# A change to a kernel

A Trainium2 kernel in raw Bass. Each change is traced through the code before it is run; then its result is given, and at the end why.

## The inputs

The reference program's inputs, by name, type and shape:

~~~text
L0_attn_x: float32 [2, 1024, 128]
L0_attn_Wq: float32 [1024, 128]
L0_attn_Wk: float32 [1024, 128]
L0_attn_Wv: float32 [1024, 128]
L0_attn_Wo: float32 [128, 1024]
L0_ffn_weight: float32 [128, 128]
L0_ffn_bias: float32 [128]
L0_ffn_delta_w: float32 [128, 4]
L0_ffn_delta_act: float32 [1]
L1_attn_W_qkv: float32 [128, 384]
L1_attn_b_qkv: float32 [384]
L1_attn_W_proj: float32 [128, 128]
L1_attn_b_proj: float32 [128]
L1_ffn_gate_w: float32 [16, 128]
L1_ffn_Wg: float32 [16, 512, 128]
L1_ffn_Wu: float32 [16, 512, 128]
L1_ffn_Wd: float32 [16, 128, 512]
L1_ffn_Sg: float32 [256, 128]
L1_ffn_Su: float32 [256, 128]
L1_ffn_Sd: float32 [128, 256]
~~~

## The kernel

This version passes the check below. Parts that the changes do not touch are left out, as marked.

~~~python
from contextlib import ExitStack
import numpy as np
import concourse.bass as bass
from concourse import mybir
P = 128
ALU = mybir.AluOpType
ACT = mybir.ActivationFunctionType
AX = mybir.AxisListType.X
F32 = mybir.dt.float32
F32R = mybir.dt.float32r
BF16 = mybir.dt.bfloat16
I32 = mybir.dt.int32
F16 = mybir.dt.float16
HOST_BF16 = mybir.dt.np(BF16)
BATCH, SEQ, D = 2, 1024, 128
TOK = BATCH * SEQ
NT = TOK // P
BT = SEQ // P
BANK = 512
# ... lines 20 to 29 left out
class Chain:
    def __init__(self, eng, sem):
        self.eng, self.sem, self.n = eng, sem, 0
    def __call__(self, ins):
        ins.then_inc(self.sem, 1)
        self.n += 1
        self.eng.wait_ge(self.sem, self.n)
class NormSems:
    def __init__(self, sem, name, by_vector=()):
        (self.stats, self.moments, self.dev, self.rdev, self.shift, self.normed, self.normed_v, self.turned,
         self.xt) = (sem(name + "_" + x) for x in (
             "stats moments dev rdev shift normed normed_v turned xt").split())
        self.by_vector = by_vector
    def wait_normed(self, eng, k, count=4):
        mine = [q for q in range(k + 1) if (q in self.by_vector) == (k in self.by_vector)]
        eng.wait_ge(self.normed_v if k in self.by_vector else self.normed, 4 * len(mine) - 4 + count)
# ... lines 46 to 50 left out
def norm_stats(dve, g, s, k, source=None):
    for t in quarter(k):
        of = g.X[:, t, :] if source is None else source[:, (t % 4) * D:(t % 4 + 1) * D]
# ... lines 54 to 61 left out
def norm_inverse(dve, g, s, k):
# ... lines 63 to 66 left out
    dve.scalar_tensor_tensor(out=g.shift[:, of], in0=g.moments[:, of, 0], scalar=-1.0, in1=g.rdev[:, of],
                             op0=ALU.mult, op1=ALU.mult).then_inc(s.shift, 1)
def norm_apply(act, g, s, k, out):
    act.wait_ge(s.shift, k + 1)
    for t in quarter(k):
        act.activation(out[:, t, 0:D], g.X[:, t, :], ACT.Identity, bias=g.shift[:, t:t + 1],
                       scale=g.rdev[:, t:t + 1]).then_inc(s.normed, 1)
def norm_apply_vector(dve, g, s, k, out):
    for t in quarter(k):
        dve.tensor_scalar(out[:, t, 0:D], g.X[:, t, :], g.moments[:, t, 0:1], g.rdev[:, t:t + 1],
                          ALU.subtract, ALU.mult).then_inc(s.normed_v, 1)
# ... lines 78 to 86 left out
def quantize_begin(dve, chain, src, dst, small, nblk, factor):
# ... lines 88 to 91 left out
    chain(dve.scalar_tensor_tensor(out=scale, in0=scale, scalar=0.25, in1=factor, op0=ALU.mult, op1=ALU.mult))
    chain(dve.reciprocal(rscale, scale))
    chain(dve.tensor_tensor(by_block(dst), by_block(src), bcast(rscale.unsqueeze(2), [P, nblk, BLK]), ALU.mult))
    chain(dve.tensor_scalar(dst, dst, FP4_MAX, -FP4_MAX, ALU.min, ALU.max))
def quantize_steps(dve, chain, dst, tmp):
    chain(dve.tensor_scalar(tmp.bitcast(I32), dst.bitcast(I32), EXP_BITS, None, ALU.bitwise_and))
    chain(dve.tensor_scalar(tmp, tmp, 1.0, 1.5 * 2.0 ** 22, ALU.max, ALU.mult))
def quantize_round(dve, chain, dst, tmp):
    chain(dve.tensor_tensor(dst, dst, tmp, ALU.add))
    chain(dve.tensor_tensor(dst, dst, tmp, ALU.subtract))
def quantize_scale(dve, dst, small, first, end):
    nblk = end - first
    d3 = by_block(dst)[:, first:end, :]
    return dve.tensor_tensor(d3, d3, bcast(small[:, 1, first:end].unsqueeze(2), [P, nblk, BLK]), ALU.mult)
class QuantFfn:
    def __init__(self, g, sem, name, after, norm_by_vector, next_banks):
        self.g, self.after, self.next_banks = g, after, next_banks
        self.norm, self.next = NormSems(sem, name + "n", norm_by_vector), NormSems(sem, name + "o", (3,))
        (self.chained, self.quanted, self.turned, self.yt, self.mapped, self.updated) = (
            sem(name + "_" + x) for x in "chained quanted turned yt mapped updated".split())
        self.chain = None
    def flat(self, k):
        return self.g.X[:, 4 * k:4 * k + 4, :].rearrange("p t d -> p (t d)")
# ... lines 115 to 136 left out
    def turn(self, pe, k):
# ... lines 138 to 141 left out
        for j in range(4):
            at = (k % 2 * 4 + j) * P
            mm = pe.transpose(g.ps[4 + k % 2][:, j * P:(j + 1) * P], g.YN[k // 2][:, at:at + P], g.ident[:, :])
# ... lines 145 to 149 left out
    def map(self, pe, k):
        g = self.g
        pe.wait_ge(self.yt, k + 1)
        for j in range(4):
            at = k * BANK + j * P
            mm = pe.matmul(g.ps[6 + k % 2][:, j * D:(j + 1) * D], g.XT[:, at:at + P], g.WQT[:, :], start=False, stop=True,
# ... lines 156 to 173 left out
E1 = 16
# ... lines 175 to 184 left out
DIAGS = [[at for J, at, q, w in u if q == P * J] for u in PIECES]
# ... lines 186 to 196 left out
ROWS = 32
SLOTS = NU
def wait(eng, sem, value):
    if not (isinstance(value, int) and value <= 0):
        eng.wait_ge(sem, value)
def stage_front(nc, g, sem):
    f1, f2 = QuantFfn(g, sem, "ffn0", g.XN, (), 4), QuantFfn(g, sem, "ffn1", g.XNS, (1,), 0)
    y = Shared()
    (y.small, y.ident, y.x0, y.x1, y.consts, y.factors, y.bias, y.chained, y.wq, y.turned, y.wqt, y.logits, y.table) = (
        sem("st_" + x) for x in "small ident x0 x1 consts factors bias chained wq turned wqt logits table".split())
    z = Shared()
    (z.w, z.ones, z.pooled, z.projected, z.query, z.key, z.value, z.scored, z.clamped, z.exped, z.masked,
     z.multiplied, z.taken, z.summedA, z.summedB, z.totalled, z.copied, z.spread, z.inverted, z.kept,
     z.broad, z.scaled, z.wo, z.summed, z.added) = (
        sem("at0_" + x) for x in (
        "w ones pooled projected query key value scored clamped exped masked multiplied taken summedA summedB "
        "totalled copied spread inverted kept broad scaled wo summed added").split())
    with ExitStack() as tmp:
# ... lines 215 to 219 left out
        K, Q = sb("K", [P, 2, SEQ]), sb("Q", [P, 2, SEQ])
        V = sb("V", [P, 2, BT, P])
# ... lines 222 to 228 left out
        S = [g.psum[:, 2 * k * BANK:2 * (k + 1) * BANK].rearrange("p (h n) -> p h n", h=2) for k in range(2)]
# ... lines 230 to 234 left out
        last = 2 * PAIRS - 1
# ... lines 236 to 240 left out
        def heads_out(p, b, at=0, end=SEQ):
            if isinstance(p, int):
                return OT[:, p, b * SEQ + at:b * SEQ + end]
            return OT[:, bass.ds(p, 1), b * SEQ + at:b * SEQ + end].rearrange("p o n -> p (o n)")
        def span(body):
            def run(eng):
                body(0, True)
                with eng.Fori(1, PAIRS - 1) as p:
# ... lines 249 to 254 left out
        def unit_done(eng, s, u):
            if DIAGS[u]:
                eng.wait_ge(z.masked, MASKED[NU] * s + MASKED[u] + 1)
            else:
                eng.wait_ge(z.exped, NU * s + u + 1)
        def add_up(eng, s, b, u, h, done):
            if u == 0:
                wait(eng, z.totalled, s - 1)
            if ADDS[u]:
                unit_done(eng, s, u)
            for k, (to, w, first, second) in enumerate(ADDS[u]):
                into = ACC[b][:, h, to:to + w]
                if second is None:
                    if h == 1:
                        eng.sem_inc(z.pooled, 1)
                    eng.tensor_copy(into, PR[first[0]][:, h, first[1]:first[1] + w]).then_inc(done, 1)
                    continue
                if first is None:
                    wait(eng, done, ADDED[NU] * s + ADDED[u] + k)
# ... lines 274 to 276 left out
                eng.tensor_tensor(into, old, PR[second[0]][:, h, second[1]:second[1] + w], ALU.add).then_inc(done, 1)
        with nc.Block() as block:
            @block.sync
            def _(sp):
# ... lines 281 to 289 left out
                def broadcast(s):
# ... lines 291 to 293 left out
                    wait(sp, z.scaled, s)
# ... lines 295 to 305 left out
                for b, loaded in enumerate((y.x0, y.x1)):
                    sp.dma_start(g.X[:, b * BT:(b + 1) * BT, :], g.i["L0_attn_x"][b].rearrange("(t p) d -> p t d", p=P)
# ... lines 308 to 318 left out
            def _(pool):
                def mask(s, u):
# ... lines 321 to 324 left out
                    for at in DIAGS[u][0:1] if even else DIAGS[u]:
                        blocks = v[:, at // P::2 if even else 4, :]
# ... lines 327 to 339 left out
            def _(act):
# ... lines 341 to 366 left out
                def first_copies(first, end):
                    for k in range(first, end):
                        act.wait_ge(z.projected, k + 1)
                        half = slice(k % 2 * BANK, (k % 2 + 1) * BANK)
                        into, done = ((Q[:, 0, half], z.query), (K[:, 0, half], z.key),
                                      (V[:, 0, 4 * (k % 2):4 * (k % 2) + 4, :].rearrange("p t f -> p (t f)"), z.value))[k // 2]
                        act.activation(into, J[k % 2], ACT.Copy).then_inc(done, 1)
# ... lines 374 to 460 left out
            def _(dve):
# ... lines 462 to 478 left out
                def scale(s, b, p):
                    dve.wait_ge(z.broad, 32 * s + 32)
                    dve.wait_ge(z.taken, 2 * s + 2)
                    dve.tensor_tensor(heads_out(p, b), heads_out(p, b), RB[:, :], ALU.mult).then_inc(z.scaled, 1)
# ... lines 483 to 521 left out
                dve.tensor_scalar(g.WQT[:, :], g.ps[7][:, 0:D], 0.5, None, ALU.mult).then_inc(y.wqt, 1)
# ... lines 523 to 574 left out
            def _(pe):
                def project(s, b, k):
# ... lines 577 to 585 left out
                    at = b * SEQ + k % 2 * BANK
                    if k < 4:
                        mm = pe.matmul(J[k % 2], W[:, k // 2, :], g.XT[:, at:at + BANK], start=True, stop=True)
                    else:
                        for t in range(4):
                            mm = pe.matmul(J[k % 2][:, t * P:(t + 1) * P], g.XT[:, at + t * P:at + (t + 1) * P],
                                           W[:, 2, :], start=True, stop=True)
                    mm.then_inc(z.projected, 1)
                def scores(s, b, u):
# ... lines 595 to 598 left out
                    for j, at, q, w in PIECES[u]:
                        for h in range(2):
                            mm = pe.matmul(S[(b + u) % 2][:, h, at:at + w], K[row[h], b, j * P:(j + 1) * P],
                                           Q[row[h], b, q:q + w], start=True, stop=True)
                    mm.then_inc(z.scored, 1)
                def multiply(s, b, u):
# ... lines 605 to 609 left out
                    for j, at, q, w in PIECES[u]:
                        for h in range(2):
                            mm = pe.matmul(O[row[h], q:q + w], V[:, b, j, row[h]], PR[u][:, h, at:at + w],
                                           start=(u < 2), stop=(u >= NU - 2), skip_group_check=True)
                    mm.then_inc(z.multiplied, 1)
                def totals(s, b, value):
# ... lines 616 to 618 left out
                    for h in range(2):
                        for j in range(2):
                            at = (2 * h + j) * ROWS
                            mm = pe.matmul(J[0][at:at + ROWS, :], g.ones[:, 0:ROWS], ACC[b][:, h, j * BANK:(j + 1) * BANK],
# ... lines 623 to 645 left out
                def out(b, first, end):
# ... lines 647 to 650 left out
                    for p in range(first, end):
                        pe.wait_ge(z.scaled, 2 * p + b + 1)
# ... lines 653 to 657 left out
                def logits(k):
# ... lines 659 to 662 left out
                    for t in quarter(k):
                        mm = pe.matmul(g.ps[2][:, t * E1:(t + 1) * E1], g.XT[:, t * P:(t + 1) * P], g.gate[:, :],
# ... lines 665 to 726 left out
                    logits(k)
                for k in (2, 3):
                    f2.next_turn(pe, k)
                for k in (2, 3):
                    logits(k)
CAP = TOK * 2 // E1
INNER = 4 * D
SHARED = 2 * D
ROW = D + E1
NCH = P // E1
CW = TOK // NCH
HALF = INNER // 2
KB = INNER // P
SEARCH_STEPS, DIGIT = 15, 2
TRIES = 2 ** DIGIT - 1
A16 = 16
DEEP = 4
QUARTERS = 4
PART = E1 // QUARTERS
def stage_experts(nc, g, sem, n, final, prepared):
    s = NormSems(sem, n + "n")
    z = Shared()
    (z.logits, z.shift, z.e_shift, z.exped, z.softmaxed, z.permuted, z.turned2, z.chain,
     z.counted, z.totalled, z.stepped, z.ranked, z.rankmm, z.posturned, z.onehot, z.listed,
     z.listcopied, z.stored, z.sharedg, z.sharedu, z.sharedgelu, z.shareducopy, z.sharedh, z.shareddown,
     z.sharedhalf, z.inited, z.doubled, z.xturned, z.xgt, z.wcopied, z.gu, z.gelued, z.hidden, z.down,
     z.scaled, z.compared) = (
        sem(n + "_" + x) for x in (
        "logits shift e_shift exped softmaxed permuted turned2 chain counted totalled "
        "stepped ranked rankmm posturned onehot listed listcopied stored sharedg sharedu "
        "sharedgelu shareducopy sharedh shareddown sharedhalf inited doubled xturned xgt wcopied gu "
        "gelued hidden down scaled compared").split())
    lanes, onehot_from, ahead, first_ahead = 2, 3, 8, 6
    z.weights = [sem(f"{n}_weights{b}") for b in range(DEEP)]
    z.gathered = [sem(f"{n}_gathered{b}") for b in range(ahead)]
    z.spread, z.indexed = sem(f"{n}_spread"), sem(f"{n}_indexed")
    z.spared = [sem(f"{n}_spared{k}") for k in range(4)]
# ... lines 764 to 769 stand in the diff
    def lane(e):
        return e % lanes
    def landed(e):
        return 32 * sum(1 for x in range(e + 1) if lane(x) == lane(e))
    with ExitStack() as tmp:
        def sb(name, shape, dt=F32):
            return tmp.enter_context(nc.sbuf_tensor(f"{n}_{name}", shape, dt))
        XNS, same, lower, units, moves, iota, tokid, SGU, SD = (
            g.XNS, g.same, g.lower, g.units, g.moves, g.iota, g.tokid, g.SGU, g.SD)
        twice = sb("twice", [P, P])
        LG, MX, SM = sb("LG", [P, NT, E1]), sb("MX", [P, NT]), sb("SM", [P, NT])
        SC = sb("SC", [P, 2, E1 * NCH])
        S2, junk, zeros = sb("S2", [P, CW]), sb("junk", [P, TRIES, CW]), sb("zeros", [P, CW])
        gt, eq, pre, pre_eq = (sb(x, [P, CW]) for x in ("gt", "eq", "pre", "pre_eq"))
        cand, cx, xx = sb("cand", [P, TRIES], I32), sb("cx", [P, TRIES], I32), sb("xx", [P, 1], I32)
        enough, digit = sb("enough", [P, TRIES]), sb("digit", [P, 1])
        cnt, cnt2 = sb("cnt", [P, TRIES], BF16), sb("cnt2", [P, 2], BF16)
        POS = sb("POS", [P, 2, E1, NCH], I32)
        PA, PB = sb("PA", [P, 2, E1, NCH], I32), sb("PB", [P, 2, E1, NCH], I32)
        FA, FB = (sb(x, [P, 2, QUARTERS, NCH, PART], F16) for x in ("FA", "FB"))
        OA, OB = (sb(x, [P, 2, QUARTERS, NCH, A16 * PART], F16) for x in ("OA", "OB"))
        LS = sb("LS", [A16 * PART, QUARTERS, PART, A16], F16)
        IDX, IDXF = sb("IDX", [P, E1, 2], I32), sb("IDXF", [P, 2])
        MASK = sb("MASK", [P, 2, TOK])
        SG = sb("SG", [P, 4, 2, BANK])
        LAST = SG[:, :, :, :].rearrange("p k j (t d) -> p (k j t) d", d=D)[:, 0:NT, :]
        SU = g.XN[:, :, :].rearrange("p (k t) d -> p k (t d)", k=2)
        WE = sb("WE", [P, DEEP, 2 * INNER + KB * D])
        XG = sb("XG", [P, ahead, 2, ROW])
        XGT = sb("XGT", [P, 2, CAP])
        WT = sb("WT", [P, DEEP, 2])
        GL, H = sb("GL", [P, 2, BANK]), sb("H", [P, 2, KB, CAP])
        EO = sb("EO", [P, DEEP, 2, D])
        ps = g.ps
        c = g.i
        def reload(eng, k):
# ... lines 806 to 811 stand in the diff
            def _(sp):
                for e in range(DEEP):
                    sp.dma_start(WE[:, e, :], c["c_We"][e]).then_inc(z.weights[e], 16)
                sp.wait_ge(z.softmaxed, 1)
                sp.dma_start(rows_dram.rearrange("(p t) r -> p t r", p=P), XNS[:, :, :]).then_inc(z.stored, 16)
                sp.wait_ge(z.chain, 1)
                sp.dma_start(sums[1].rearrange("(p t) d -> p t d", p=P), bcast(zeros[:, 0:D].unsqueeze(1), [P, NT, D])
                             ).then_inc(z.inited, 16)
                sp.wait_ge(z.sharedhalf, 4)
                sp.dma_start(sums[0].rearrange("(p t) d -> p t d", p=P), g.XB[:, :, :]).then_inc(z.inited, 16)
                for e in range(DEEP, E1):
                    sp.wait_ge(z.down, e - DEEP + 1)
                    sp.dma_start(WE[:, e % DEEP, :], c["c_We"][e]).then_inc(z.weights[e % DEEP], 16)
                sp.wait_ge(z.scattered[1], landed(E1 - 3))
                for k in range(4):
                    sp.dma_start(LAST[:, 4 * k:4 * k + 4, :], sums[1].rearrange("(p t) d -> p t d", p=P)[:, 4 * k:4 * k + 4, :]
                                 ).then_inc(z.reloaded[k], 16)
                sp.wait_ge(z.scattered[0], landed(E1 - 2))
                for k in (0, 2):
                    reload(sp, k)
                if final is not None:
                    for k in range(4):
                        sp.wait_ge(z.copied2 if k % 2 else z.copied, k // 2 + 1)
                        sp.dma_start(final.rearrange("b s d -> (b s) d").rearrange("(t p) d -> p t d", p=P)[:, 4 * k:4 * k + 4, :],
                                     g.XN[:, 4 * k:4 * k + 4, :]).then_inc(z.written, 16)
                    sp.wait_ge(z.written, 64)
            @block.gpsimd
            def _(pool):
                def gath(e):
                    if e % PART == 0:
                        pool.wait_ge(z.indexed, e // PART + 1)
                    for k in range(2):
                        pool.indirect_dma_start(XG[:, e % ahead, k, :], None, rows_dram,
                                                bass.IndirectOffsetOnAxis(ap=IDX[:, e, k:k + 1], axis=0)).then_inc(z.gathered[e % ahead], 16)
                for o in range(8):
                    k, j = o // 2, o % 2
                    pool.wait_ge(z.shareducopy, k + 1)
                    pool.wait_ge(z.stepped, o + 5)
                    pool.tensor_tensor(SG[:, k, j, :], SG[:, k, j, :], SU[:, k % 2, j * BANK:(j + 1) * BANK], ALU.mult).then_inc(z.sharedh, 1)
                pool.wait_ge(z.stored, 16)
                def scatter(e):
                    pool.wait_ge(z.scaled, 2 * e + 2)
                    wait(pool, z.scattered[lane(e)], landed(e) - 32)
                    for k in range(2):
                        pool.indirect_dma_start(sums[lane(e)], bass.IndirectOffsetOnAxis(ap=IDX[:, e, k:k + 1], axis=0),
                                                EO[:, e % DEEP, k, :], None, compute_op=ALU.add).then_inc(z.scattered[lane(e)], 16)
                for e in range(first_ahead):
                    if e == DEEP:
                        pool.wait_ge(z.xturned, 2)
                    gath(e)
                pool.wait_ge(z.inited, 16 * lanes)
                scatter(0)
                for e in range(first_ahead, ahead):
                    gath(e)
                for e in range(1, E1 - 1):
                    scatter(e)
                    if e + ahead - 1 < E1:
# ... lines 869 to 874 stand in the diff
                    norm_deviation(act, g, s)
                    turn_scalar(act, g.XT, s.turned, s.xt, ps[0:2])
                act.wait_ge(z.shift, 1)
                act.activation(LG[:, :, :], LG[:, :, :], ACT.Exp).then_inc(z.exped, 1)
                act.activation(twice[:, :], g.ident[:, :], ACT.Copy, scale=2.0).then_inc(z.doubled, 1)
                for k in range(4):
                    act.wait_ge(z.sharedg, k + 1)
                    act.activation(SG[:, k, :, :].rearrange("p j n -> p (j n)"), g.psum[:, 4 * BANK:6 * BANK],
                                   ACT.Gelu).then_inc(z.sharedgelu, 1)
                    act.wait_ge(z.sharedu, k + 1)
                    wait(act, z.sharedh, 2 * (k - 1))
                    act.activation(SU[:, k % 2, :], g.psum[:, 6 * BANK:8 * BANK], ACT.Copy).then_inc(z.shareducopy, 1)
                for k in range(4):
                    act.wait_ge(z.shareddown, k + 1)
                    act.activation(g.XB[:, 4 * k:4 * k + 4, :].rearrange("p t d -> p (t d)"), ps[k % 2], ACT.Copy,
                                   scale=0.5).then_inc(z.sharedhalf, 1)
                def expert(e):
                    for h in range(2):
                        if h == (e == 0) and e + 1 < E1:
                            act.wait_ge(z.xturned, e + 2)
                            act.activation(XGT[:, (e + 1) % 2, :], ps[2 + (e + 1) % 2][:, 0:CAP], ACT.Copy).then_inc(z.xgt, 1)
                        act.wait_ge(z.gu, 2 * e + h + 1)
                        wait(act, z.hidden, 2 * e + h - 1)
                        act.activation(GL[:, h, :], ps[4 + h][:, :], ACT.Gelu).then_inc(z.gelued, 1)
                act.wait_ge(z.xturned, 1)
                act.activation(XGT[:, 0, :], ps[2][:, 0:CAP], ACT.Copy).then_inc(z.xgt, 1)
                for e in range(E1):
                    expert(e)
                if final is None:
                    act.activation(MX[:, 0:1], g.eps[:, 0:1], ACT.Sqrt).then_inc(z.table, 1)
                act.wait_ge(z.scattered[0], landed(E1 - 2))
                for k in (1, 3):
                    reload(act, k)
                if final is not None:
                    for k in (0, 2):
                        act.wait_ge(z.resummed, k + 1)
                        act.activation(g.XN[:, 4 * k:4 * k + 4, :].rearrange("p t d -> p (t d)"), ps[4 + k], ACT.Copy
                                       ).then_inc(z.copied, 1)
                else:
                    for k in range(4):
                        act.wait_ge(s.stats, 4 * k + 4)
                        act.activation(g.X[:, 4 * k:4 * k + 4, :].rearrange("p t d -> p (t d)"), ps[4 + k], ACT.Copy
# ... lines 917 to 919 left out
            def _(dve):
# ... lines 921 to 929 left out
                lg = ps[2][:, 0:NT * E1].rearrange("p (t e) -> p t e", e=E1)
                ch(dve.tensor_reduce(MX[:, :], lg, AX, ALU.max))
                dve.tensor_tensor(LG[:, :, :], lg, bcast(MX[:, :].unsqueeze(2), [P, NT, E1]), ALU.subtract).then_inc(z.shift, 1)
                dve.wait_ge(z.exped, 1)
                ch(dve.tensor_reduce(SM[:, :], LG[:, :, :], AX, ALU.add))
                ch(dve.reciprocal(SM[:, :], SM[:, :]))
                dve.tensor_tensor(SC[:, :, :].rearrange("p q (e c) -> p c q e", c=NCH),
                                  LG[:, :, :].rearrange("p (c q) e -> p c q e", q=2),
                                  bcast(SM[:, :].rearrange("p (c q) -> p c q", q=2).unsqueeze(3), [P, NCH, 2, E1]),
                                  ALU.mult).then_inc(z.permuted, 1)
                dve.tensor_tensor(XNS[:, :, D:ROW], LG[:, :, :], bcast(SM[:, :].unsqueeze(2), [P, NT, E1]),
                                  ALU.mult).then_inc(z.softmaxed, 1)
                dve.wait_ge(z.turned2, 1)
                ch(dve.tensor_copy(S2[:, :], ps[3][:, 0:CW]))
                for i in range(SEARCH_STEPS):
                    dve.wait_ge(z.stepped, i + 1)
                    for k in range(TRIES):
                        last = dve.tensor_scalar(junk[:, k, :], S2[:, :], cand[:, k:k + 1].bitcast(F32), 0.0, ALU.is_ge,
                                                 ALU.add, accum_out=cnt[:, k:k + 1])
# ... lines 949 to 951 left out
                    dve.tensor_scalar(enough[:, :], ps[3][:, 256:256 + TRIES], float(CAP), 0.0, ALU.is_ge, ALU.add,
                                      accum_out=digit[:, :]).then_inc(z.ranked, 1)
                    dve.wait_ge(z.ranked, 3 * i + 2)
                    dve.tensor_scalar(xx[:, :], digit[:, :], units[:, i:i + 1], None, ALU.mult).then_inc(z.ranked, 1)
# ... lines 956 to 959 left out
                dve.tensor_scalar(gt[:, :], S2[:, :], thr, 0.0, ALU.is_gt, ALU.add, accum_out=cnt2[:, 0:1]).then_inc(z.compared, 1)
                dve.tensor_scalar(eq[:, :], S2[:, :], thr, 0.0, ALU.is_equal, ALU.add, accum_out=cnt2[:, 1:2]).then_inc(z.compared, 1)
                dve.wait_ge(z.compared, 2)
                dve.tensor_tensor_scan(pre[:, :], gt[:, :], zeros[:, :], 0.0, ALU.add, ALU.add).then_inc(z.onehot, 1)
                ch(dve.tensor_tensor_scan(pre_eq[:, :], eq[:, :], zeros[:, :], 0.0, ALU.add, ALU.add))
                dve.wait_ge(z.onehot, 1)
                dve.wait_ge(z.rankmm, 1)
                dve.scalar_tensor_tensor(out=pre[:, :], in0=pre[:, :], scalar=ps[3][:, 257:258], in1=gt[:, :],
                                         op0=ALU.add, op1=ALU.mult).then_inc(z.onehot, 1)
                ch(dve.scalar_tensor_tensor(out=pre_eq[:, :], in0=pre_eq[:, :], scalar=ps[3][:, 258:259], in1=eq[:, :],
                                            op0=ALU.add, op1=ALU.mult))
                dve.wait_ge(z.onehot, 2)
                dve.scalar_tensor_tensor(out=pre[:, :], in0=pre[:, :], scalar=-1.0, in1=pre_eq[:, :],
                                         op0=ALU.add, op1=ALU.add).then_inc(z.onehot, 1)
                dve.wait_ge(z.posturned, 1)
                flat = "p q e c -> p (q e c)"
                def list_out(f):
                    dve.wait_ge(z.listed, f + 1)
                    dve.tensor_tensor(LS[:, f, :, :], lists[f].rearrange("a (b e) -> a e b", e=PART),
                                      bcast(g.own[0:A16 * PART, :].unsqueeze(2), [A16 * PART, PART, A16]), ALU.mult).then_inc(z.listcopied, 1)
# ... lines 980 to 996 left out
                for f in range(QUARTERS):
                    if f == 1:
                        places(slice(PART, E1))
# ... lines 1000 to 1005 left out
                    for q in range(2):
                        dve.tensor_tensor(OA[:, q, f, :, :].rearrange(of, e=PART), bcast(FA[:, q, f, :, :].unsqueeze(2), wide), spread, ALU.is_equal)
                        ch(dve.tensor_tensor(OB[:, q, f, :, :].rearrange(of, e=PART), bcast(FB[:, q, f, :, :].unsqueeze(2), wide), spread, ALU.is_equal))
                        dve.tensor_tensor(OB[:, q, f, :, :], OB[:, q, f, :, :], tokid[:, q, :, :], ALU.mult).then_inc(z.onehot, 1)
                        if f > 1 and q == 0:
                            list_out(f - 1)
                    if f > 1:
                        index(f - 1)
                list_out(QUARTERS - 1)
                def expert(e):
                    dve.wait_ge(z.gathered[e % ahead], 32 * (e // ahead) + 32)
                    wait(dve, z.scaled, 2 * (e - DEEP + 1))
                    dve.tensor_scalar(WT[:, e % DEEP, :], XG[:, e % ahead, :, D + e:D + e + 1].rearrange("p k o -> p (k o)"), 0.5, None,
                                      ALU.mult).then_inc(z.wcopied, 1)
                    for h in range(2):
                        dve.wait_ge(z.gelued, 2 * e + h + 1)
                        wait(dve, z.down, e - 1)
                        dve.tensor_tensor(H[:, e % 2, 2 * h:2 * h + 2, :].rearrange("p k c -> p (k c)"), GL[:, h, :],
                                          ps[6 + h][:, :], ALU.mult).then_inc(z.hidden, 1)
                        if e == 0 and h == 0:
                            index(QUARTERS - 1)
                        if e and h == 0:
                            rows_out(e - 1)
                def rows_out(d):
                    dve.wait_ge(z.down, d + 1)
                    if d >= DEEP:
                        dve.wait_ge(z.scattered[lane(d - DEEP)], landed(d - DEEP))
                    dve.wait_ge(z.wcopied, d + 1)
                    for k in range(2):
                        dve.tensor_scalar(EO[:, d % DEEP, k, :], ps[d % 2][:, k * D:(k + 1) * D], WT[:, d % DEEP, k:k + 1],
                                          None, ALU.mult).then_inc(z.scaled, 1)
                def mask(piece):
                    half, k = piece % 4, piece // 4
                    if piece == 0:
                        dve.wait_ge(z.indexed, QUARTERS)
                        dve.tensor_copy(IDXF[:, :], IDX[:, E1 - 1, :]).then_inc(z.masked, 1)
                        dve.wait_ge(z.masked, 1)
                    dve.tensor_scalar(MASK[:, k, half * BANK:(half + 1) * BANK], g.token[:, half * BANK:(half + 1) * BANK],
                                      IDXF[:, k:k + 1], None, ALU.is_equal).then_inc(z.masked, 1)
                for e in range(E1):
# ... lines 1046 to 1052 stand in the diff
                        dve.tensor_copy(g.XN[:, 4 * k:4 * k + 4, :].rearrange("p t d -> p (t d)"), ps[4 + k]).then_inc(z.copied2, 1)
                else:
                    for k in range(4):
                        dve.wait_ge(z.resummed, k + 1)
                        norm_stats(dve, g, s, k, ps[4 + k])
                        if k:
                            norm_inverse(dve, g, s, k - 1)
                    norm_inverse(dve, g, s, 3)
            @block.tensor
            def _(pe):
                if not prepared:
                    turn_tensor(pe, g, XNS[:, :, 0:D], s.normed, s.turned, s.xt, ps[0:2])
                    for t in range(NT):
                        pe.wait_ge(s.xt, t // 4 + 1)
                        mm = pe.matmul(ps[2][:, t * E1:(t + 1) * E1], g.XT[:, t * P:(t + 1) * P], g.gate[:, :],
                                       start=True, stop=True)
                    mm.then_inc(z.logits, 1)
                pe.wait_ge(z.permuted, 1)
                for q in range(2):
                    mm = pe.transpose(ps[3][:, q * P:(q + 1) * P],
                                      SC[:, q, :], g.ident[:, :])
                mm.then_inc(z.turned2, 1)
                def shared_in(o):
                    k, j = o // 4, o % 4
                    if j == 0:
                        wait(pe, z.sharedgelu, k)
                    if j == 2:
                        wait(pe, z.shareducopy, k)
                    mm = pe.matmul(ps[4 + j][:, :], SGU[:, j * P:(j + 1) * P], g.XT[:, k * BANK:(k + 1) * BANK],
                                   start=True, stop=True)
                    if j % 2:
                        mm.then_inc(z.sharedu if j == 3 else z.sharedg, 1)
                def shared_x(k):
                    wait(pe, z.sharedhalf, k - 1)
                    pe.matmul(ps[k % 2][:, :], twice[:, :], g.X[:, 4 * k:4 * k + 4, :].rearrange("p t d -> p (t d)"),
                              start=True, stop=False, skip_group_check=True)
                def shared_down(k, first, end):
                    if first == 0:
# ... lines 1091 to 1142 left out
                    for k in range(2):
                        mm = pe.transpose(ps[2 + e % 2][:, k * P:(k + 1) * P], XG[:, e % ahead, k, 0:D], g.ident[:, :])
                    mm.then_inc(z.xturned, 1)
                def expert(e):
                    if 0 < e < E1 - 1:
                        turn(e + 1)
                    pe.wait_ge(z.weights[e % DEEP], 16 * (e // DEEP) + 16)
                    pe.wait_ge(z.xgt, e + 1)
                    for h in range(2):
                        wait(pe, z.gelued, 2 * (e - 1) + h + 1)
                        wait(pe, z.hidden, 2 * (e - 1) + h + 1)
                        for m in range(2):
                            for j in range(2):
                                at = m * INNER + (2 * h + j) * P
                                mm = pe.matmul(ps[4 + 2 * m + h][:, j * CAP:(j + 1) * CAP], WE[:, e % DEEP, at:at + P],
                                               XGT[:, e % 2, :], start=True, stop=True)
                        mm.then_inc(z.gu, 1)
                        if e == 0 and h == 0:
                            list_in(QUARTERS - 1)
                            turn(1)
                        if e and h == 0:
                            down(e - 1)
                    if e == 0:
                        spread(QUARTERS - 1)
                def down(e):
                    pe.wait_ge(z.hidden, 2 * e + 2)
                    pe.wait_ge(z.indexed, QUARTERS - 1 if e == 0 else QUARTERS)
                    wait(pe, z.scaled, 2 * (e - 1))
                    for k in range(2):
                        for j in range(KB):
                            at = 2 * INNER + j * D
                            mm = pe.matmul(ps[e % 2][:, k * D:(k + 1) * D], H[:, e % 2, j, k * P:(k + 1) * P],
                                           WE[:, e % DEEP, at:at + D], start=(j == 0), stop=(j == KB - 1))
                    mm.then_inc(z.down, 1)
                list_in(0)
                spread(0)
                list_in(1)
                spread(1)
# ... lines 1181 to 1201 stand in the diff
                    stir(pe, g, 2, g.XT[:, 0:BANK], 3)
H1, DH1 = 16, 8
SCALE1 = DH1 ** -0.5
QUADS = H1 // 4
STEPS1 = 2 * QUADS
UNITS = 2 * BT
HALVES = 2 * STEPS1
KROWS = 9 * DH1
PARTS = 3
PROWS = PARTS * DH1
BROWS = PARTS * 2 * BT
MROW = KROWS + BROWS
KALL = MROW + 2
STACKS = 2
MPARTS = 2
MPRODUCTS = MPARTS * MPARTS * DH1
MROWS = MPRODUCTS + MPARTS * 2 * BT
KEY_DMAS = 2 * MPARTS * MPARTS
MSTACK_DMAS, MSTACK_FIRST = 2 + 4 * MPARTS * MPARTS, 2
ROW_AT = 3
STACK_DMAS, STACK_FIRST = 19, 2
PRS = 4
LEAD = 12
FIRST_OUT, SECOND_OUT = 117, 124
CHUNKS1 = 64 * STEPS1
RING = 3
WIDE, WIDE_BANKS = 44, (6, 2, 0)
def ring_order():
    order = []
    def turn(c):
        if c < CHUNKS1:
            order.append(("max", c))
        if c % 32 == ROW_AT and 32 < c < CHUNKS1 + 4:
            order.append(("row", c // 32 - 1))
    for c in range(4 * LEAD):
        turn(c)
    for gu in range(STEPS1 * UNITS):
        for h in range(4):
# ... lines 1240 to 1257 left out
def stage_alibi_attention(nc, g, sem):
    s_, last_norm = NormSems(sem, "at1n", (0, 2)), NormSems(sem, "at1o", (0, 1, 3))
    y, z = Shared(), Shared()
    (y.bscaled, y.projected, y.vdone, y.varea, y.high, y.rest, y.mid, y.split, y.table) = (
        sem("at1p_" + x) for x in "bscaled projected vdone varea high rest mid split table".split())
    (z.factors, z.vzero, z.vready, z.factored, z.maxed, z.reduced, z.halves,
     z.mready, z.mturned, z.mhigh, z.msplit, z.mrows, z.scored, z.exped, z.multiplied, z.taken,
     z.oturned, z.inverted, z.normed, z.yturned, z.yt, z.yt_last, z.out, z.biased, z.added, z.logits, z.table) = (
        sem("at1_" + x) for x in (
# ... lines 1267 to 1269 left out
    z.stacks = [sem(f"at1_stacks{t}") for t in range(STACKS)]
    z.mkeys = sem("at1_mkeys")
    z.mstacks = [sem(f"at1_mstacks{t}") for t in range(STACKS)]
    with ExitStack() as tmp:
# ... lines 1274 to 1276 left out
        F = g.XB[:, :, :].rearrange("p (b t) d -> p b (t d)", b=2)
        SPL = sb("SPL", [P, 4, PARTS, SEQ], BF16)
        V = sb("V", [P, NT, D])
        Y = sb("Y", [P, NT, D])
# ... lines 1281 to 1283 left out
        VG = sb("VG", [P, 2, BT, 4, 32])
# ... lines 1285 to 1289 left out
        ps = g.ps
        PJ, V_BANKS = [2, 4, 2, 0], [6, 7, 4, 4]
# ... lines 1292 to 1312 left out
        def maxima_rows(eng, hs, k):
            t, half = hs // 2 % STACKS, hs % 2
            eng.wait_ge(z.msplit, hs + 1)
            into = QS[MROW + k:MROW + k + 1, t, :, :].rearrange("o h (i a n) -> o (h i) a n", a=2, n=P)[:, :, half, :]
            eng.dma_start(into, MR[:, k, :]).then_inc(z.mrows, 16)
        def max_part_rows(eng, s, sides, done):
            q, b, t = s // 2, s % 2, s % STACKS
            for k, ready in enumerate((y.high, y.mid)):
                for side in sides:
                    into, n = (QM, KM)[side], 2 * b + side
                    eng.wait_ge(ready, n + 1)
                    for r in range(MPARTS):
                        product = MPARTS * k + r if side == 0 else MPARTS * r + k
                        for h in range(2):
                            row = 64 * h + DH1 * product
                            eng.dma_start(into[row:row + DH1, t, :, :], SPL[q + QUADS * h::2 * QUADS, n, k, :]
                                         ).then_inc(done, 16)
# ... lines 1330 to 1335 left out
        with nc.Block() as block:
            @block.sync
            def _(sp):
# ... lines 1339 to 1353 left out
                def max_first_rows(t):
                    for h in range(2):
                        at = 64 * h + MPRODUCTS
                        sp.dma_start(QM[at:at + MROWS - MPRODUCTS, t, :, :].rearrange("r p n -> r (p n)"), g.i["c_max_qrows"]
                                     ).then_inc(z.mstacks[t], 16)
                def max_bias_rows(s):
                    for h in range(2):
                        at = 64 * h + MPRODUCTS
                        sp.dma_start(KM[at:at + MROWS - MPRODUCTS, s % STACKS, :, :].rearrange("r p n -> r (p n)"),
# ... lines 1363 to 1391 left out
            def _(pool):
                def values(s):
                    q, b = s // 2, s % 2
                    for h in range(4):
                        col = DH1 * (4 * q + h)
                        done = pool.tensor_tensor(VG[:, b, :, h, 0:DH1], V[:, b * BT:(b + 1) * BT, col:col + DH1],
                                                  bcast(bv[:, col:col + DH1].unsqueeze(1), [P, BT, DH1]), ALU.add)
                    done.then_inc(z.vready, 1)
# ... lines 1400 to 1409 left out
                pool.wait_ge(y.varea, NT // 4)
                pool.wait_ge(z.factors, 16)
                for gu in range(STEPS1 * UNITS):
                    s, _, half, J = place(gu)
                    if is_diagonal(gu):
# ... lines 1415 to 1417 left out
                        pool.tensor_tensor(pr, pr, FAC[:, 4 * (s // 2):4 * (s // 2) + 4, :], ALU.mult).then_inc(z.factored, 1)
                    if gu % UNITS == 5 and 0 < s <= 4:
                        pool.tensor_tensor(g.X[:, 4 * s - 4:4 * s, :], g.X[:, 4 * s - 4:4 * s, :],
                                           bcast(HB[:, :].unsqueeze(1), [P, 4, D]), ALU.add).then_inc(z.biased, 1)
# ... lines 1422 to 1425 left out
            def _(act):
                def normalised(k):
                    for t in quarter(k):
                        act.activation(g.XN[:, t, :], g.X[:, t, :], ACT.Identity, bias=g.shift[:, t:t + 1],
# ... lines 1430 to 1487 left out
            def _(dve):
                def normalised(k):
                    for t in quarter(k):
                        dve.tensor_scalar(g.XN[:, t, :], g.X[:, t, :], g.moments[:, t, 0:1], g.rdev[:, t:t + 1],
                                          ALU.subtract, ALU.mult).then_inc(s_.normed_v, 1)
                def rest(n):
                    dve.wait_ge(y.high, n + 1)
                    wait(dve, y.split, n - 1)
                    if n % 2:
                        dve.scalar_tensor_tensor(out=F[:, 1, :], in0=g.psum[:, PJ[n] * BANK:(PJ[n] + 2) * BANK],
                                                 scalar=bq[:, 1:2], in1=SPL[:, n, 0, :], op0=ALU.add,
                                                 op1=ALU.subtract).then_inc(y.rest, 1)
                        return
                    for a in range(2):
                        done = dve.scalar_tensor_tensor(out=wide(F[:, 0, :])[:, a, :, :], in0=wide(g.psum[:, PJ[n] * BANK:(PJ[n] + 2) * BANK])[:, a, :, :],
                                                        scalar=bq[:, 0:1], in1=parts(n, 0)[:, a, :, :], op0=ALU.add,
                                                        op1=ALU.subtract)
                    done.then_inc(y.rest, 1)
                def low(n):
# ... lines 1507 to 1510 left out
                    for a in range(2):
                        done = dve.tensor_tensor(parts(n, 2)[:, a, :, :], wide(F[:, 0, :])[:, a, :, :], parts(n, 1)[:, a, :, :], ALU.subtract)
                    done.then_inc(y.split, 1)
                normalised(0)
                dve.tensor_scalar(W[:, 0:D], W[:, 0:D], SCALE1, None, ALU.mult).then_inc(y.bscaled, 1)
                dve.tensor_scalar(bq[:, 0:1], bq[:, 0:1], SCALE1, None, ALU.mult).then_inc(y.bscaled, 1)
# ... lines 1517 to 1536 left out
                def maxima(hs):
# ... lines 1538 to 1541 left out
                    dve.tensor_scalar(NM[:, :], M1[:, :], -1.0, None, ALU.mult).then_inc(z.mready, 1)
# ... lines 1543 to 1549 left out
                def normalise(hs):
# ... lines 1551 to 1557 left out
                    dve.tensor_tensor(Y[:, t0:t0 + 4, q * 32:q * 32 + 32].rearrange("p t (h d) -> p t h d", h=4), t4[:, :, :, 0:DH1],
                                      bcast(RR[:, half, :, :].unsqueeze(3), [P, 4, 4, DH1]), ALU.mult).then_inc(z.normed, 1)
# ... lines 1560 to 1569 left out
                def add_out(k):
                    dve.wait_ge(z.biased, k + 1)
                    dve.wait_ge(z.out, k + 1)
                    dve.tensor_tensor(flat(g.X, k), flat(g.X, k), proj_bank[k], ALU.add).then_inc(z.added, 1)
# ... lines 1574 to 1612 left out
            def _(pe):
# ... lines 1614 to 1632 left out
                stir(pe, g, 7, flat(g.X, 0), 1)
                turn_norm(0)
                turn_norm(1)
                stir(pe, g, 7, flat(g.X, 0), 1)
# ... lines 1637 to 1674 left out
                def multiply(gu):
                    s, t, half, J = place(gu)
                    if gu == 0:
                        pe.wait_ge(y.varea, NT // 4)
# ... lines 1679 to 1720 left out
                def logits(k):
                    pe.wait_ge(last_norm.xt, k + 1)
                    for t in quarter(k):
                        mm = pe.matmul(ps[2][:, t * E1:(t + 1) * E1], g.XT[:, t * P:(t + 1) * P], g.gate[:, :],
# ... lines 1725 to 1786 left out
def build(nc, i, out):
    with ExitStack() as ctx:
# ... lines 1789 to 1791 left out
        def sem(name):
            held.append(nc.alloc_semaphore(name))
            return held[-1]
# ... lines 1795 to 1800 left out
        g.X, g.XN, g.XB = (sb(x, [P, NT, D]) for x in ("X", "XN", "XB"))
        g.XT = sb("XT", [P, TOK])
        g.XNS = sb("XNS", [P, NT, D + E1])
        g.gate = sb("gate", [P, E1])
# ... lines 1805 to 1818 left out
        g.stats, g.moments = sb("stats", [P, NT, 6]), sb("moments", [P, NT, 2])
        g.dev, g.rdev, g.shift = sb("dev", [P, NT]), sb("rdev", [P, NT]), sb("shift", [P, NT])
        g.WQT, g.afactor = sb("WQT", [P, D]), sb("afactor", [P, 1])
        g.psum = ctx.enter_context(nc.psum_tensor("psum", [P, 8 * BANK], F32))
        g.ps = [g.psum[:, k * BANK:(k + 1) * BANK] for k in range(8)]
        stage_front(nc, g, sem)
        renew()
        stage_experts(nc, g, sem, "moe0", None, True)
        renew()
        stage_alibi_attention(nc, g, sem)
        renew()
        stage_experts(nc, g, sem, "moe1", out, True)
def arrays(x):
# ... lines 1832 to 1852 left out
    tok = part[:, None, None] * NT + (2 * np.arange(NCH)[None, None, :] + np.arange(2)[None, :, None])
    a["c_tokid"] = np.repeat(tok, A16 * PART, axis=2).reshape(P, 2, NCH, A16 * PART).astype(np.float16)
    a["c_token"] = np.tile((part[None, :] * NT + np.arange(NT)[:, None]).reshape(1, TOK).astype(np.float16), (P, 1))
# ... lines 1856 to 1862 left out
    wd = t(x["L1_ffn_Wd"]).reshape(E1, KB, P, D).transpose(0, 2, 1, 3).reshape(E1, P, KB * D)
# ... lines 1864 to 1913 left out
~~~

## The check

Each version is built for the chip and then run in the instruction-level simulator with its race detector on. The run must end, and the outputs must be finite and agree with the reference within bounds. A version can fail by a data race, a semaphore race, a deadlock, NaN or inf, wrong values, a read of memory that it has not written, or a refusal by the build. The simulator fills memory that was never written with NaN and refuses most reads of bytes that still belong to an earlier tile.

## Change 1, to the kernel above

~~~diff
--- before.py
+++ after.py
@@ -764,6 +764,7 @@
     z.reloaded = [sem(f"{n}_reloaded{k}") for k in range(4)]
     z.scattered = [sem(f"{n}_scattered{v}") for v in range(lanes)]
     z.masked, z.copied, z.copied2, z.written = (sem(n + "_" + x) for x in "masked copied copied2 written".split())
+    z.merged, z.merged2 = sem(n + "_merged"), sem(n + "_merged2")
     z.resummed, z.table, z.kept = (sem(n + "_" + x) for x in "resummed table kept".split())
     rows_dram = nc.dram_tensor(f"{n}_rows_dram", [TOK, ROW], F32).ap()
     sums = [nc.dram_tensor(f"{n}_{x}_dram", [TOK, D], F32).ap() for x in ("sum", "spare")]
@@ -806,6 +807,10 @@
             eng.dma_start(g.X[:, 4 * k:4 * k + 4, :], sums[0].rearrange("(p t) d -> p t d", p=P)[:, 4 * k:4 * k + 4, :]
                           ).then_inc(z.spared[k], 16)
         spreads = [ps[f % 2][:, BANK // 2:BANK // 2 + 2 * PART] for f in range(QUARTERS)]
+        def merge(eng, k, done):
+            eng.wait_ge(z.reloaded[k], 16)
+            eng.wait_ge(z.spared[k], 16)
+            eng.tensor_tensor(g.X[:, 4 * k:4 * k + 4, :], g.X[:, 4 * k:4 * k + 4, :], LAST[:, 4 * k:4 * k + 4, :], ALU.add).then_inc(done, 1)
         lists = [ps[f % 2][0:A16 * PART, 0:A16 * PART] for f in range(QUARTERS)]
         with nc.Block() as block:
             @block.sync
@@ -869,6 +874,7 @@
                         wait(pool, z.xturned, e)
                         wait(pool, z.wcopied, e)
                         gath(e + ahead - 1)
+                merge(pool, 3, z.merged2)
             @block.scalar
             def _(act):
                 if not prepared:
@@ -1046,7 +1052,13 @@
                     expert(e)
                     if 0 <= e - onehot_from < 8:
                         mask(e - onehot_from)
-                rows_out(E1 - 1)
+                dve.wait_ge(z.scattered[lane(E1 - 1 - DEEP)], landed(E1 - 1 - DEEP))
+                dve.wait_ge(z.wcopied, E1)
+                for k in range(2):
+                    dve.wait_ge(z.down, E1 + k)
+                    dve.tensor_scalar(EO[:, (E1 - 1) % DEEP, k, :], ps[k][:, 0:D], WT[:, (E1 - 1) % DEEP, k:k + 1],
+                                      None, ALU.mult).then_inc(z.scaled, 1)
+                merge(dve, 2, z.merged)
                 if final is not None:
                     for k in (1, 3):
                         dve.wait_ge(z.resummed, k + 1)
@@ -1181,21 +1193,35 @@
                 list_in(2)
                 turn(0)
                 spread(2)
+                def last_down(h, k):
+                    for j in (2 * h, 2 * h + 1):
+                        at = 2 * INNER + j * D
+                        mm = pe.matmul(ps[k][:, 0:D], H[:, (E1 - 1) % 2, j, k * P:(k + 1) * P], WE[:, (E1 - 1) % DEEP, at:at + D],
+                                       start=(j == 0), stop=(j == KB - 1))
+                    if h:
+                        mm.then_inc(z.down, 1)
                 for e in range(E1):
                     expert(e)
-                down(E1 - 1)
+                pe.wait_ge(z.scaled, 2 * E1 - 2)
+                for h in range(2):
+                    pe.wait_ge(z.hidden, 2 * E1 - 1 + h)
+                    for k in range(2):
+                        last_down(h, k)
                 pe.wait_ge(z.masked, 9)
-                pe.wait_ge(z.scaled, 2 * E1)
-                for t in range(NT):
-                    for k in range(2):
+                for k in range(2):
+                    pe.wait_ge(z.scaled, 2 * E1 - 1 + k)
+                    for t in range(NT):
                         pe.matmul(ps[4 + t // 4][:, (t % 4) * D:(t % 4 + 1) * D], MASK[:, k, t * P:(t + 1) * P],
                                   EO[:, (E1 - 1) % DEEP, k, :], start=(t % 4 + k == 0), stop=False, skip_group_check=True)
-                for k in range(4):
+                for k in range(2):
                     pe.wait_ge(z.reloaded[k], 16)
                     pe.matmul(ps[4 + k], g.ident[:, :], LAST[:, 4 * k:4 * k + 4, :].rearrange("p t d -> p (t d)"),
                               start=False, stop=False, skip_group_check=True)
                 for k in range(4):
-                    pe.wait_ge(z.spared[k], 16)
+                    if k < 2:
+                        pe.wait_ge(z.spared[k], 16)
+                    else:
+                        pe.wait_ge(z.merged if k == 2 else z.merged2, 1)
                     pe.matmul(ps[4 + k], g.ident[:, :], g.X[:, 4 * k:4 * k + 4, :].rearrange("p t d -> p (t d)"),
                               start=False, stop=True, skip_group_check=True).then_inc(z.resummed, 1)
                 if final is None:
~~~

### Trace

1. The diff, hunk by hunk.
 - Semaphores `z.merged` and `z.merged2` are added per expert stage.
 - `merge(eng, k, done)` is defined: wait `reloaded[k]` and `spared[k]`, then `g.X[4k:4k+4] += LAST[4k:4k+4]`.
 - The gpsimd queue ends with `merge(pool, 3, z.merged2)`.
 - The vector queue replaces `rows_out(E1 - 1)` by an inline loop reading `ps[0][:, 0:D]` and `ps[1][:, 0:D]` into `EO[:, 3, k, :]`, then does `merge(dve, 2, z.merged)`.
 - The tensor queue replaces `down(15)` by `last_down(h, k)` on banks 0 and 1. The MASK loop becomes k-outer, the LAST matmuls cover k = 0, 1 only, and the X matmuls for k = 2, 3 wait on the merges.

2. Are there too many semaphores? Counting the names, one expert stage holds about 78 and the four stages together hold about 300, above the 256 that the Trainium skill gives. So the passing code must recycle them at `renew()`, whose body is left out. Two more in one stage stay far below the limit. Each new semaphore has one incrementer (vector or gpsimd) and one waiter (tensor), at value 1.

3. Are banks 0 and 1 free when `last_down` starts? Experts 0..14 each give two `z.scaled` increments, so `pe.wait_ge(z.scaled, 2 * E1 - 2)` is 30 and covers `rows_out(14)`, which reads bank 0, and `rows_out(13)`, which reads bank 1. The list and spread uses of these banks are read by vector instructions issued no later than expert 0, and `rows_out` finishes later on that in-order queue. Free.

4. Can that wait of 30 be met? `rows_out(14)` is issued in the vector's `expert(15)` at h = 0. It needs `z.down` 15, from `down(14)`, which the tensor queue issues inside its own `expert(15)` at h = 0. `down(14)` needs `hidden` 30 and `scaled` 26. `rows_out(14)` also needs `scattered[lane(10)]`, lane 0, at 192, which comes from scatters up to expert 10. None of these needs anything later on the tensor queue. It closes.

5. The `z.down` values. After `down(14)` the count is 15. In `last_down`, `if h:` gives one increment for (1, 0) and one for (1, 1), hence 16 and 17. The vector waits `E1 + k` = 16, 17. Matmuls complete in program order on TensorE according to the Trainium skill, so 16 means that bank 0 is complete. The sync queue's largest wait on `z.down` is 12, so the extra count harms nothing.

6. Are the accumulations right? For k = 0, h = 0 runs j = 0 with start and j = 1 without; then k = 1 does the same in bank 1; h = 1 adds j = 2, 3 with stop at j = 3. Two groups are open at once. The skill's PSUM page says a start clears bits over one bank × the written quadrants, so opening bank 1 leaves bank 0's bits alone. Each resumed matmul continues a group that is open in its own bank, without `skip_group_check`; nothing in the printed lines opens a second group in the same bank in between.

7. Are the operands ready? H slot `15 % 2` = 1, j = 0, 1 are produced at `hidden` 31 and j = 2, 3 at 32; the waits are `2 * E1 - 1 + h` = 31 and 32. H holds 256 columns, so `k*P:(k+1)*P` stays inside. WE slot 3 was waited for in `expert(15)` and the last reload of that slot is for e = 15. The dropped `z.indexed` wait at 4 was already met by this queue in `down(1)`.

8. Does the vector read a bank that the tensor queue is writing? At `z.down` 16 the vector reads bank 0 while the tensor queue writes bank 1, then banks 4 to 7. These are different banks. At 17 it reads bank 1, which is no longer written. No collision.

9. Is the EO slot free? Slot 3 was last scattered by expert 11. `scattered[1]` must reach `landed(11)` = 32·6 = 192. Could expert 13's scatter help fill that count? `scatter(13)` itself waits `landed(13) - 32` = 192 before issuing, so no mixing of increments arises. `wcopied` 16 covers WT slot 3, written by the vector's `expert(15)`.

10. The MASK loop. `scaled` 31 orders `EO[:, 3, 0, :]`, and 32 orders `EO[:, 3, 1, :]`. With k outermost, k = 0 at t = 0, 4, 8, 12 has `start` true and clears its bank; t = 1, 2, 3 find clear bits and overwrite; k = 1 finds set bits everywhere and adds. The start is the first write into each bank, so no partial sum is lost. Banks 4 to 7 were last read for `gelued` and `hidden` of expert 15; `hidden` 32 has been waited for, and each hidden product follows its gelu. `masked` reaches 9: piece 0 gives two and the other seven give one each.

11. Is the merge data written first? LAST[2] and LAST[3] come from the sync DMAs, each with its own `reloaded[k]` at 16. X[2] is reloaded by sync and X[3] by the scalar queue, each with its own `spared[k]`. `merge` waits for both at the full 16, which the skill requires for landed data. One DMA per semaphore, so no sharing.

12. Can the merges block a producer of their inputs? The gpsimd merge follows `scatter(14)`, the last scatter, so all scatters are already issued. The reloads need only those scatters. The scalar's `reload(act, 3)` stands before its waits on `resummed` or `s.stats`. The vector's merge follows its last EO write, and its later waits on `resummed` are downstream. Quarters 0 and 1 depend on no merge. No cycle exists.

13. Is X read after the merge and overwritten only later? The tensor queue waits `merged` for k = 2 and `merged2` for k = 3 before its X matmul. With `final is None`, the scalar writes X quarter k after `s.stats` 4k + 4; those statistics come after `resummed` k + 1, so after that read. With a final output, XN is written instead. Quarters 2 and 3 previously received X and LAST through two identity matmuls; now their sum goes through one. No term is lost or doubled, and the accumulation still ends with stop.

14. Are the new instructions legal? Both merges use float32 SBUF operands at partition 0 with shape [128, 4, 128]. The gpsimd one touches no PSUM. The output coincides exactly with in0, so there is no shifted overlap. Its neighbours are indirect DMAs on XG and EO, with no shared bytes. The vector merge shares no bytes with the EO writes before it, and the two-input operands start in the same quadrant.

15. Forecast: nothing found fails. The riskiest new access is the in-place X merge on two engines feeding the tensor queue; it is closed by `pe.wait_ge(z.merged if k == 2 else z.merged2, 1)` and the two waits in `merge`. The small residue of doubt lies in the treatment of two open groups in separate banks. The version should pass.

Verdict before the run: it passes the check (chance of passing: 91 in 100).

### Result

The version passed the check. It also gave the right result on a Trainium2 chip.

## Why change 1 passed

A near version failed with a data race:

~~~text
RaceCondition: Single-core race (core 0)
WRITE(moe0_EO) without proper synchronization with prior op READ(moe0_EO) that updates moe0_scattered1 to 176, but this WRITE only waited on moe0_scattered1 >= 160 since its last clear or decrement (144 increments before that are not counted). The prior op is SDMA packets on SWDGE queue 0 (qPoolDynamic) engines 0,1,2,3,4,5,6,7,8,9,10,11,12,13,14,15 (#54 on engine 0).
[cut]
~~~

From that version to this one:

~~~diff
--- before.py
+++ after.py
@@ -1053,4 +1053,6 @@
                     if 0 <= e - onehot_from < 8:
                         mask(e - onehot_from)
+                dve.wait_ge(z.scattered[lane(E1 - 1 - DEEP)], landed(E1 - 1 - DEEP))
+                dve.wait_ge(z.wcopied, E1)
                 for k in range(2):
                     dve.wait_ge(z.down, E1 + k)
~~~

The easiest break is the reuse of `EO[:, 3, k, :]`. Expert 15 writes slot 15 % 4 = 3, which expert 11's two scatter DMAs read. The removed `rows_out(E1 - 1)` carried the wait on that read, so the inlined loop has to carry it: `dve.wait_ge(z.scattered[lane(E1 - 1 - DEEP)], landed(E1 - 1 - DEEP))`, that is lane 1 at 32·6 = 192 (experts 1, 3, 5, 7, 9, 11).

The near version lacks that line and `dve.wait_ge(z.wcopied, E1)`. Its message says the write had waited only for `moe0_scattered1 >= 160`, which is `landed(9)`, taken in `rows_out(13)`. The prior read raises the count to 176 = 160 + 16, so it is likely the first of expert 11's two scatters, reading `EO[:, 3, 0, :]`. No other printed wait of the vector queue on `scattered[1]` reaches 192; the 192 that `rows_out(14)` waits for is on lane 0.

The deciding rule comes from the message and the Trainium skill's DMA page: a DMA's full completion increment shows a waiter that it is done with its bytes, and a partial count does not, so a compute engine's write over its source is safe behind a wait for that. The banks, the 16 and 17 of `z.down`, and the merges hold as well. `z.wcopied` orders the weights in WT; the message does not speak of it.

The trace in hindsight. The forecast was right. Step 9 decided it: slot 3, expert 11, lane 1, `landed(11)` = 192, and `scatter(13)` held back until 192 so it cannot fill that count; the near version's race confirms that the lane 1 wait is needed. The recount gives 78 semaphores per expert stage and 301 in all, `scaled` 30, `hidden` 31 and 32, `down` 16 and 17, `masked` 9. Step 15 named the X merge as riskiest; the near run shows a real race at EO instead, while no run shows a merge without its waits. Step 2 rests on the left-out `renew()`, and step 3 partly on left-out `index` and spread lines. The passed check, with the right result on the chip, settles step 15's doubt over two groups open in separate banks.

To carry over. When a helper call is inlined to split its work, list every wait the helper held. Check that the wait for the last DMA reading the reused slot stands before a compute engine's new write, at that DMA's full count.
